# A change to a kernel

A Trainium2 kernel in raw Bass. Each change is traced through the code before it is run; then its result is given, and at the end why.

## The inputs

The reference program's inputs, by name, type and shape:

~~~text
x: float32 [6250, 256]
src: int32 [200000]
dst: int32 [200000]
L0_gnn_W: float32 [4, 256, 64]
L0_gnn_a_src: float32 [4, 64]
L0_gnn_a_dst: float32 [4, 64]
L0_mix_Wqkv: float32 [256, 768]
L0_mix_Wout: float32 [256, 256]
L0_mix_gamma: float32 [256]
L0_ffn_W_gat: float32 [256, 16]
L0_ffn_att_src: float32 [4, 4]
L0_ffn_att_dst: float32 [4, 4]
L0_ffn_b_gat: float32 [16]
L0_ffn_ln_gamma: float32 [16]
L0_ffn_ln_beta: float32 [16]
L0_ffn_W1: float32 [4, 256, 512]
L0_ffn_b1: float32 [4, 512]
L0_ffn_W2: float32 [4, 512, 256]
L0_ffn_b2: float32 [4, 256]
L0_ffn_edge_index: int32 [2, 131072]
~~~

## The kernel

This version passes the check below. Parts that the changes do not touch are left out, as marked.

~~~python
from contextlib import ExitStack, contextmanager
import concourse.bass as bass
from concourse import mybir
ALU = mybir.AluOpType
ACT = mybir.ActivationFunctionType
AX = mybir.AxisListType
F32 = mybir.dt.float32
I32 = mybir.dt.int32
BF16 = mybir.dt.bfloat16
P = 128
N = 6250
D = 256
H = 4
# ... lines 14 to 33 left out
LOT = 8
BIG = 1.0e38
EPS = 1e-5
FIRST_UNITS = 192
# ... lines 38 to 41 left out
ROWS = H * (BUNDLE + 1)
# ... lines 43 to 48 left out
        self.chunks = chunks
# ... lines 50 to 56 left out
        self.tag, self.chunks, self.grid, self.slope = tag, chunks, grid, slope
# ... lines 58 to 61 left out
    def __init__(self, engine, sem, start=0):
        self.engine, self.sem, self.n = engine, sem, start
# ... lines 64 to 69 left out
        self.dve, self.link = dve, link
# ... lines 71 to 97 left out
def bcast(ap, shape):
    return ap.to_broadcast(shape)
# ... lines 100 to 103 left out
        def sem(name):
            held.append(s.enter_context(nc.semaphore(name)))
            return held[-1]
# ... lines 107 to 117 left out
        ctx.enter_context(nc.allow_non_contiguous_dma(reason="small tables"))
# ... lines 119 to 182 left out
        def sb(name, shape, dt=F32):
            return ctx.enter_context(nc.sbuf_tensor(name, shape, dt))
# ... lines 185 to 188 left out
        self.ident = sb("identity", [P, P])
        self.ones = sb("ones", [P, P])
        self.before = sb("before", [P, P])
# ... lines 192 to 194 left out
        self.spread = sb("x1_mean_and_inverse_root_of_variance", [P, TILES, 2])
# ... lines 196 to 201 left out
def constants(nc, c, sem):
    made_iota, cs = sem("made_iota"), sem("const_step")
    with nc.sbuf_tensor("shifted_row", [P, P], I32) as shr, nc.sbuf_tensor("shifted_col", [P, 1], I32) as shc, \
            nc.sbuf_tensor("shifted_row_f", [P, P], F32) as shrf, nc.sbuf_tensor("shifted_col_f", [P, 1], F32) as shcf, \
# ... lines 206 to 242 left out
def nodes_and_keys(nc, c, sem, d, x, gw, gas, gad, wqkv, src, dst, edges, rows, window_ends, KM, gnn, ffn):
    GT = 7
    GROUPS = TILES // GT
    RING = 4
# ... lines 247 to 251 left out
    loaded, step, measured, rooted, ahead = (sem("in_" + n) for n in ("weights_in", "step", "measured", "rooted", "xn_ready"))
    turned, copied, projected, taken_z, taken_k = (sem("in_" + n) for n in ("turned", "copied", "projected", "z_taken", "k_taken"))
# ... lines 254 to 258 left out
    with ExitStack() as s:
        def sb(name, shape, dt=F32):
            return s.enter_context(nc.sbuf_tensor(name, shape, dt))
        X = sb("in_x", [P, 2, GT, D])
        XT = sb("in_xn_transposed", [P, RING, 2, P])
# ... lines 264 to 281 left out
        HALF = sb("edges_half_under_window", [P, TILES + 1])
# ... lines 283 to 296 left out
        PT = s.enter_context(nc.psum_tensor("ps_in_turn", [P, 2, 512], F32))
        PZ = s.enter_context(nc.psum_tensor("ps_in_z", [P, 2, 512], F32))
        PK = s.enter_context(nc.psum_tensor("ps_in_k", [P, 2, 512], F32))
        ps = s.enter_context(nc.psum_tensor("edges_ps", [P, 2, 512], F32))
# ... lines 301 to 303 left out
        at = {}
# ... lines 305 to 479 left out
        def _(sp):
# ... lines 481 to 520 left out
            for q in range(RING):
                count = 16 * len(range(q, TILES, RING))
# ... lines 523 to 528 left out
        def _(pe):
            def turn(v):
# ... lines 531 to 562 left out
        def _(act):
# ... lines 564 to 567 left out
            def copy(v):
                act.wait_ge(turned, v + 1)
                if v >= RING:
                    act.wait_ge(projected, v - RING + 1)
                    act.wait_ge(xt_stored[v % RING], 16 * (v // RING))
                act.copy(XT[:, v % RING, :, :], PT[:, v % 2, 0:D].rearrange("p (k i) -> p k i", k=2)).then_inc(copied, 1)
# ... lines 574 to 598 left out
class StepTables:
    def __init__(self, nc, kept, g):
        def keep(name, shape, dt=F32):
            return kept.enter_context(nc.sbuf_tensor(g.tag + name, shape, dt))
        self.dst = keep("_local_dst", [P, g.grid])
# ... lines 604 to 606 left out
def step_tables(nc, c, sem, d, g, e, window_hot, beside):
    t = g.tag
    B = g.blocks
    loaded, step, given, made = sem(t + "_rows_loaded"), sem(t + "_table_step"), sem(t + "_table_pe"), sem(t + "_step_iota")
# ... lines 611 to 614 left out
    turned, taken = sem(t + "_cols_turned"), sem(t + "_cols_taken")
    S, NB = BUNDLE, BUNDLES
    with ExitStack() as s:
        def sb(name, shape, dt=F32):
            return s.enter_context(nc.sbuf_tensor(t + name, shape, dt))
        R = sb("_pair_rows", [P, B, P, 2])
# ... lines 621 to 638 left out
        before = sb("_end_before", [1, 1])
# ... lines 640 to 653 left out
        ps = s.enter_context(nc.psum_tensor(t + "_table_ps", [P, 2, 512], F32))
        pt = s.enter_context(nc.psum_tensor(t + "_cols_ps", [P, 2, 512], F32))
        block = s.enter_context(nc.Block())
        first, last = ends[:, 0:B], ends[:, B:2 * B]
# ... lines 658 to 662 left out
        at = {}
# ... lines 664 to 801 left out
def edge_dst_scores(nc, c, sem, d, g, e, window_hot, beside, keep=None):
    t = g.tag
    S = 32
# ... lines 805 to 807 left out
    cleared, turned, kept, spread, taken, chain, split, onehot, looked, scored, apart, sp_apart = (sem(t + "_ed_" + n) for n in (
# ... lines 809 to 811 left out
        def sb(name, shape, dt=F32):
            return s.enter_context(nc.sbuf_tensor(t + name, shape, dt))
# ... lines 814 to 925 left out
class Mix:
    def __init__(self, nc, s, c, sem, d, x, wqkv, wout, gamma, key_max):
        def sb(name, shape, dt=F32):
            return s.enter_context(nc.sbuf_tensor("mix_" + name, shape, dt))
# ... lines 930 to 934 left out
        self.XT = sb("xn_transposed", [P, 3, 2, P])
# ... lines 936 to 948 left out
        ps = s.enter_context(nc.psum_tensor("mix_ps", [P, 2, 512], F32))
        self.PA, self.PB = ps[:, 0, :], ps[:, 1, :]
        (self.weights_in, self.step, self.spread, self.kv, self.shifted, self.expd, self.summed, self.kept) = (
            sem("ctx_" + n) for n in ("weights_in", "step", "spread", "kv", "shifted", "exp", "summed", "kept"))
        self.maxed, self.totalled, self.inverted, self.sampled, self.scaled = (
            sem("mix_q_" + n) for n in ("maxed", "totalled", "inverted", "sampled", "scaled"))
# ... lines 955 to 971 left out
        first = self.KEYS // 13
# ... lines 973 to 1164 left out
def stream(nc, kept, c, sem, d, g, e, x, wqkv, wout, gamma, key_max):
    t = g.tag
    S, NB = BUNDLE, BUNDLES
    F = g.width + 1
    BUF = 4
    PIECE = S // 2
    LOW = 32
    GAP = P - 1 + LOW
    AT_ONCE = BUNDLES_AT_ONCE
# ... lines 1174 to 1185 left out
    cleared, packed, es_turned, scanned, lined, line_taken, line_scanned, carried, carry_taken, shifted = (
        sem(t + "_" + n) for n in ("rows_cleared", "scores_packed", "scores_turned", "runs_scanned", "line_made", "line_taken",
                                   "line_scanned", "carried", "carry_taken", "scores_shifted"))
    rows_weighed, w_turned, weighed, dipped, faded, link_step, onehot = (
        sem(t + "_" + n) for n in ("rows_weighed", "weights_turned", "weighed", "fade_rows", "faded", "score_step", "onehot"))
    scaled, scaled_too, multiplied, added, rescaled, zeroed, made = (
        sem(t + "_" + n) for n in ("rows_scaled", "rows_scaled_too", "step_summed", "step_added", "sums_rescaled", "sums_zeroed",
                                   "selectors_made"))
    with ExitStack() as s2:
        def sb(name, shape, dt=F32):
            return s2.enter_context(nc.sbuf_tensor(t + name, shape, dt))
        G = sb("_gathered", [P, 2, S, g.row + H])
        ZW = sb("_scaled", [P, BUF, g.row])
        OH = sb("_dst_onehot", [P, 2, PIECE, P])
        RR = sb("_resets_of_rows", [ROWS, 2, AT_ONCE, P + 1])
# ... lines 1201 to 1203 left out
        ES = sb("_scores", [P, H, S + 1])
        X = sb("_run_maximum", [ROWS, GAP + P])
# ... lines 1206 to 1208 left out
        MF = sb("_maximum_until", [ROWS, P])
        MB = sb("_maximum", [ROWS, P])
        AR = sb("_score_rows_shifted", [ROWS, P + 1])
        WR = sb("_weight_rows", [ROWS, P + 1])
# ... lines 1213 to 1215 left out
        W = sb("_edge_weights", [P, 2, H, S + 1])
        ps = s2.enter_context(nc.psum_tensor(t + "_step_ps", [P, BUF, 512], F32))
        pq = s2.enter_context(nc.psum_tensor(t + "_score_ps", [P, 2, 512], F32))
        p_row, p_line, p_car = pq[0:ROWS, 0, 0:P], pq[0:LOW + 1, 1, 0:ROWS], pq[0:ROWS, 1, ROWS:ROWS + 2]
        p_w, p_f = pq[:, 0, P:P + ROWS], pq[:, 1, ROWS + 2:ROWS + 2 + H]
# ... lines 1221 to 1309 left out
        def _(pe):
            def turn_scores(j):
# ... lines 1312 to 1315 left out
                pe.transpose(p_row, ES[:].rearrange("p h u -> p (h u)"), c.ident[:]).then_inc(es_turned, 1)
            def make_line(j):
# ... lines 1318 to 1323 left out
                pe.matmul(p_line, X[:, P - 1:P + LOW], c.ident[0:ROWS, 0:ROWS], start=True, stop=True).then_inc(lined, 1)
# ... lines 1325 to 1329 left out
            def turn_weights(j):
                pe.wait_ge(rows_weighed, j + 1)
                if j:
                    pe.wait_ge(weighed, j)
                pe.transpose(p_w, WR[:, 0:P], c.ident[0:ROWS, 0:ROWS]).then_inc(w_turned, 1)
# ... lines 1335 to 1338 left out
                pe.matmul(p_f, FO[:, j % 2, :], DT[:], start=True, stop=True).then_inc(faded, 1)
            def multiply(i, u):
                st = i * S + u
                if by_dve[u]:
                    pe.wait_ge(scaled, on_dve[st + 1])
# ... lines 1344 to 1347 left out
                if u % PIECE == 0:
                    pe.wait_ge(onehot, st // PIECE + 1)
                pe.matmul(ps[:, st % BUF, 0:g.row], OH[:, st // PIECE % 2, u % PIECE, :], ZW[:, st % BUF, :],
                          start=True, stop=True).then_inc(multiplied, 1)
# ... lines 1352 to 1370 left out
        def _(dve):
            link = Chain(dve, link_step)
            def hot(piece):
                if piece >= 2:
                    dve.wait_ge(multiplied, (piece - 1) * PIECE)
                cut = slice(piece * PIECE, (piece + 1) * PIECE)
                dve.tensor_tensor(OH[:, piece % 2], bcast(e.dst[:, cut].unsqueeze(2), [P, PIECE, P]),
                                  bcast(c.row[:].unsqueeze(1), [P, PIECE, P]), ALU.is_equal).then_inc(onehot, 1)
            def pack(j):
# ... lines 1380 to 1385 left out
                dve.scalar_tensor_tensor(ES[:, :, 0:S], SS[:], g.slope, SS[:], ALU.mult, ALU.max).then_inc(packed, 1)
# ... lines 1387 to 1397 left out
            def scan_line(j):
# ... lines 1399 to 1406 left out
                dve.tensor_tensor_scan(RT[LOW:LOW + 1, 0:LINE][:, ::-1], WL[LOW:LOW + 1, n, 0:LINE][:, ::-1],
                                       LN[LOW:LOW + 1, :][:, ::-1], -BIG, ALU.add, ALU.max).then_inc(line_scanned, 1)
                link(dve.tensor_copy(by_head(LN[0:1, 0:ROWS])[:, :, 0:1], by_head(RT[0:1, 2:2 + ROWS])[:, :, S:S + 1]))
            def shift(j):
# ... lines 1411 to 1418 left out
                dve.tensor_tensor(AR[:, 0:P], p_row, MB[:], ALU.subtract).then_inc(shifted, 1)
                link(dve.tensor_tensor(AR[:, P:P + 1], CAR[:, 0:1], MB[:, 0:1], ALU.subtract))
                dve.tensor_scalar(AR[:, P:P + 1], AR[:, P:P + 1], 0.0, None, ALU.min).then_inc(shifted, 1)
            def fade_rows(j):
                dve.wait_ge(rows_weighed, j + 1)
                if j:
                    dve.wait_ge(faded, j)
                dve.scalar_tensor_tensor(DT[:], B4[0:ROWS, :], WR[:, P:P + 1], B4[0:ROWS, :], ALU.mult, ALU.subtract
                                         ).then_inc(dipped, 1)
            def scale(i, u):
                st = i * S + u
                if u == 2:
                    dve.wait_ge(weighed, i + 1)
                if st >= BUF:
                    dve.wait_ge(multiplied, st - (BUF - 1))
                dve.tensor_tensor(ZW[:, st % BUF, :].rearrange("p (h f) -> p h f", h=H),
                                  G[:, i % 2, u, 0:g.row].rearrange("p (h f) -> p h f", h=H),
                                  bcast(W[:, i % 2, :, u].unsqueeze(2), [P, H, F]), ALU.mult).then_inc(scaled, 1)
            def of_window(w):
                return ACC[:, bass.ds(w, 1), :].rearrange("p w f -> p (w f)")
            def rescale(i, w):
                dve.wait_ge(faded, i + 1)
# ... lines 1441 to 1445 left out
            def add(st, w):
                dve.wait_ge(multiplied, st + 1)
# ... lines 1448 to 1450 left out
                dve.tensor_tensor(to, to, ps[:, st % BUF, 0:g.row], ALU.add).then_inc(added, 1)
            dve.memset(RR[:], -BIG).then_inc(cleared, 1)
            dve.memset(ES[:], 0.0).then_inc(zeroed, 1)
            dve.memset(X[:], 0.0).then_inc(zeroed, 1)
            dve.memset(LN[:], -BIG).then_inc(zeroed, 1)
# ... lines 1456 to 1512 left out
class SortedRows:
    def __init__(self, nc, kept):
        def keep(name, shape, dt=F32):
            return kept.enter_context(nc.sbuf_tensor("edges_" + name, shape, dt))
        self.keys = keep("sorted", [P, WIDE])
        self.unit = keep("unit_place", [P, UNITS], I32)
class UnitScatter:
    def __init__(self, c, d, rows):
        self.keys, self.unit, self.done, self.first = rows.keys, rows.unit, 0, 0
# ... lines 1522 to 1525 left out
    def share(self, pool, n):
        for u in range(self.done, self.done + n):
            lot, v = u // LOT, u - self.first
            if lot >= 2:
                pool.wait_ge(self.scattered[(lot - 2) % 3], 16 * LOT * ((lot - 2) // 3 + 1))
            pool.indirect_dma_start(
                out=self.out, out_offset=bass.IndirectOffsetOnAxis(ap=self.unit[:, v:v + 1], axis=0),
                in_=self.keys[:, v * UNIT:(v + 1) * UNIT], in_offset=None, bounds_check=ROOM - 1,
                oob_is_err=False).then_inc(self.scattered[lot % 3], 16)
# ... lines 1535 to 1550 left out
        self.keys, self.unit, self.first = keys, unit, FIRST_UNITS
        sp.dma_start(keys[:], self.late_keys).then_inc(self.late_loaded, 16)
        sp.dma_start(unit[:], self.late_unit).then_inc(self.late_loaded, 16)
    def beside_nodes(self, pool, x_out):
        pool.wait_ge(self.late_loaded, 32)
        while self.done < UNITS:
            lot = (self.done - FIRST_UNITS) // LOT
            if lot >= 3:
                pool.wait_ge(x_out, (lot - 1) // 2)
            self.share(pool, min(LOT, UNITS - self.done))
        self.landed(pool)
class ChunkTables:
    def __init__(self, nc, kept, g):
        def keep(name, shape, dt=F32):
            return kept.enter_context(nc.sbuf_tensor(g.tag + name, shape, dt))
        self.dst = keep("_local_dst", [P, g.grid])
# ... lines 1567 to 1569 left out
        self.last = keep("_last_chunk_of_window", [1, TILES], I32)
        self.last_bundle = keep("_last_bundle_of_window", [1, TILES], I32)
        self.last_place = keep("_place_in_last_bundle", [1, TILES], I32)
def chunk_tables(nc, c, sem, d, g, e, window_ends, window_hot):
    t = g.tag
    B = g.grid // P
    loaded, step, made, given, turned, taken, line_stored, line_in, stored = (sem(t + n) for n in (
        "_keys_loaded", "_table_step", "_chunk_iota", "_table_pe", "_cols_turned", "_cols_taken", "_line_stored", "_line_in",
        "_marks_stored"))
    with ExitStack() as s:
        def sb(name, shape, dt=F32):
            return s.enter_context(nc.sbuf_tensor(t + name, shape, dt))
# ... lines 1582 to 1596 left out
        ps = s.enter_context(nc.psum_tensor(t + "_table_ps", [P, 512], F32))
# ... lines 1598 to 1605 left out
        at = {}
# ... lines 1607 to 1665 left out
        def _(pe):
            pe.wait_ge(step, at["windows"])
            pe.transpose(ps[0:B, 0:P], wchunk[:], c.ident[:]).then_inc(given, 1)
# ... lines 1669 to 1673 left out
class EdgeGather:
    def __init__(self, nc, kept, c, d, g, e):
        self.rows, self.src, self.chunks, self.done = d[g.tag + "_rows"], e.src, g.chunks, 0
        self.out = kept.enter_context(nc.sbuf_tensor(g.tag + "_gathered", [P, GATHERED, SPAN, 20], F32))
        self.got = [c.held.enter_context(nc.semaphore("%s_rows_got%d" % (g.tag, k))) for k in range(GATHERED)]
    def ahead(self, pool, looked):
        for lot in range(AHEAD // LOT):
            if lot >= 2:
                pool.wait_ge(looked, 2 * (lot - 1))
            self.share(pool, LOT)
    def share(self, pool, n, scaled=None):
        end = min(self.chunks, self.done + n)
        for k in range(self.done, end):
            j, u = divmod(k, SPAN)
            if j >= GATHERED and u == 0:
                pool.wait_ge(scaled, j - GATHERED + 1)
# ... lines 1690 to 1695 left out
class Experts:
# ... lines 1697 to 1700 left out
    def __init__(self, nc, s, c, sem, d, w1, b1, w2, b2):
        def sb(name, shape, dt=F32):
            return s.enter_context(nc.sbuf_tensor("exp_" + name, shape, dt))
        E, HC, GT = self.E, self.HC, self.GT
        self.c, self.d, self.given = c, d, (w1, b1, w2, b2)
        self.W1 = sb("w1", [P, E, 2, self.HID])
        self.W2 = sb("w2", [P, E, HC, D])
        self.B1 = sb("b1", [P, E, HC])
        self.B2 = sb("b2", [P, E, D])
        self.X = sb("x", [P, 2, GT, D])
        self.XN = sb("xn", [P, GT, D])
# ... lines 1712 to 1720 stand in the diff
        self.stored = [sem("exp_stored%d" % k) for k in range(4)]
        steps, before = [], None
        for q in range(self.tiles(0)):
            steps.append(("turn", 0, 0, q))
        for i in range(self.GROUPS):
            for e in range(E):
                for q in range(HC):
                    steps.append(("up", i, e, q))
                    if before is not None and q < self.tiles(before[0]):
                        steps.append(("down",) + before + (q,))
                    if e == 2 and q < self.tiles(i + 1):
                        steps.append(("turn", i + 1, 0, q))
                before = (i, e)
        for q in range(self.tiles(before[0])):
            steps.append(("down",) + before + (q,))
        self.steps, count, self.number = steps, {"turn": 0, "up": 0, "down": 0}, {}
        for step in steps:
            self.number[step] = count[step[0]]
            count[step[0]] += 1
    def tiles(self, i):
        return max(0, min(self.GT, TILES - i * self.GT))
    def part(self, j, late):
        per = self.EARLY + self.LATE
        if j * per >= len(self.steps):
            return []
        first = j * per + late * self.EARLY
# ... lines 1747 to 1750 left out
    def load_weights(self, sp):
        w1, b1, w2, b2 = self.given
        self.load(sp, 0)
        sp.dma_start(self.B2[:], b2.partition_broadcast(P)).then_inc(self.w_in, 16)
        sp.dma_start(self.B1[:], b1.rearrange("e (c i) -> i e c", c=self.HC)).then_inc(self.w_in, 16)
        sp.dma_start(self.W1[:], w1.rearrange("e (k i) h -> i e k h", k=2)).then_inc(self.w_in, 16)
        sp.dma_start(self.W2[:], w2.rearrange("e (c i) o -> i e c o", c=self.HC)).then_inc(self.w_in, 16)
    def load(self, sp, i):
        if i >= 2:
            sp.wait_ge(self.made, (i - 1) * self.GT)
        n, v = self.tiles(i), i * self.GT
        sp.dma_start(self.X[:, i % 2, 0:n, :], self.d["x1"][v * P:(v + n) * P, :].rearrange("(t i) d -> i t d", i=P)
                     ).then_inc(self.x_in[i % 2], 16)
    def sync(self, sp, j, late):
        for step in self.part(j, late):
            kind, i, e, q = step
            if kind == "turn" and q == 0 and i + 1 < self.GROUPS:
                self.load(sp, i + 1)
            if kind == "down":
                m, v = self.number[step], i * self.GT + q
                sp.wait_ge(self.taken, m + 1)
                sp.dma_start(self.d["expert_rows"][v * P:(v + 1) * P, e, :], self.O[:, m % 4, :]).then_inc(self.stored[m % 4], 16)
# ... lines 1773 to 1775 left out
    def lead(self, j):
        kinds = [kind for kind, *_ in self.part(j, 0)[0:2]]
        return kinds.index("turn") if "turn" in kinds else len(kinds)
    def tensor(self, pe, steps):
        for step in steps:
            kind, i, e, q = step
            n = self.number[step]
            if kind == "turn":
                pe.wait_ge(self.made, n + 1)
                if n:
                    pe.wait_ge(self.copied, n)
                for k in range(2):
                    last = pe.transpose(self.PT[:, k * P:(k + 1) * P], self.XN[:, q, k * P:(k + 1) * P], self.c.ident[:])
                last.then_inc(self.turned, 1)
            if kind == "up":
                w = self.tiles(i) * P
                if n == 0:
                    pe.wait_ge(self.w_in, 64)
                if e == 0 and q == 0:
                    pe.wait_ge(self.copied, self.number["turn", i, 0, self.tiles(i) - 1] + 1)
                if n:
                    pe.wait_ge(self.gelu, n)
                for k in range(2):
                    last = pe.matmul(self.PH[:, 0:w], self.W1[:, e, k, q * P:(q + 1) * P], self.XT[:, i % 2, k, 0:w],
                                     start=k == 0, stop=k == 1)
                last.then_inc(self.hidden, 1)
            if kind == "down":
                pe.wait_ge(self.gelu, self.number["up", i, e, self.HC - 1] + 1)
# ... lines 1804 to 1810 stand in the diff
        for step in self.part(j, late):
            kind, i, e, q = step
            n = self.number[step]
            if kind == "turn":
# ... lines 1815 to 1821 stand in the diff
                unit = i * self.E + e
                if unit >= 2:
                    old = divmod(unit - 2, self.E)
                    act.wait_ge(self.product, self.number[("down",) + old + (self.tiles(old[0]) - 1,)] + 1)
                if n == 0:
                    act.wait_ge(self.w_in, 64)
                act.wait_ge(self.hidden, n + 1)
                act.activation(self.HT[:, e % 2, q, 0:w], self.PH[:, 0:w], ACT.Gelu, bias=self.B1[:, e, q:q + 1]
                               ).then_inc(self.gelu, 1)
    def vector(self, dve, j, late):
        for step in self.part(j, late):
            kind, i, e, q = step
            n = self.number[step]
            if kind == "turn":
                v = i * self.GT + q
                mv = self.c.spread[:, v, :]
                dve.wait_ge(self.x_in[i % 2], 16 * (i // 2 + 1))
                if i:
                    dve.wait_ge(self.turned, self.number["turn", i - 1, 0, q] + 1)
                dve.tensor_scalar(self.XN[:, q, :], self.X[:, i % 2, q, :], mv[:, 0:1], mv[:, 1:2], ALU.subtract, ALU.mult
                                  ).then_inc(self.made, 1)
            if kind == "down":
                dve.wait_ge(self.product, n + 1)
                if n >= 4:
# ... lines 1846 to 1876 stand in the diff
        MF = sb("_maximum_until", [P, P])
        MB = sb("_maximum", [P, P])
        AR = sb("_score_rows_shifted", [P, P])
        XE = sb("_maximum_at_ends", [P, P])
# ... lines 1881 to 1886 stand in the diff
        THERE = sb("_missing", [P, H, S])
        XC = sb("_chunk_maximum", [P, H, S + 1])
        CF = sb("_chunk_maximum_until", [P, H, S + 1])
        CB = sb("_chunk_maximum_of_window", [P, 2, H, S + 1])
        FA = sb("_fade_arguments", [P, H, S + 1])
        FX = sb("_fades", [P, H, S + 1])
        CS = sb("_chunk_sums", [P, SUMS, S + 1])
# ... lines 1894 to 1909 stand in the diff
            return slice(k * HALF + 1, (k + 1) * HALF + 1)
        @block.sync
        def _(sp):
            def resets(j):
                n = j % 2
                if j >= 2:
                    sp.wait_ge(shifted, 2 * (j - 1))
                for h in range(H):
                    sp.dma_start(RR[h * S:(h + 1) * S, n].rearrange("u k e -> u (k e)"),
                                 d[t + "_resets"][j * S:(j + 1) * S].rearrange("u k e -> u (k e)")).then_inc(resets_in[n], 16)
            def keep_states(j):
                sp.wait_ge(state_kept, j + 1)
# ... lines 1922 to 1924 left out
            experts.load_weights(sp)
            sp.wait_ge(empty_made, 1)
            sp.dma_start(d[t + "_states"][NB, :, 0, :], EMPTY[:]).then_inc(empty_stored, 16)
            for j in range(NB):
                if j + 1 < NB:
                    resets(j + 1)
                experts.sync(sp, j, 0)
                experts.sync(sp, j, 1)
# ... lines 1933 to 1935 left out
            experts.sync(sp, NB, 0)
# ... lines 1937 to 1939 left out
            experts.stored_all(sp)
        @block.gpsimd
        def _(pool):
            gather.share(pool, g.chunks, scaled)
        @block.tensor
        def _(pe):
            def bundle(j, first):
                experts.tensor(pe, experts.part(j, 0)[:experts.lead(j)])
# ... lines 1948 to 1974 stand in the diff
        @block.scalar
        def _(act):
            def fade(j):
                act.wait_ge(aligned, j + 1)
                act.activation(FX[:], FA[:], ACT.Exp).then_inc(faded, 1)
            def copy_states(j):
                n = j % 2
                act.wait_ge(state_summed, j + 1)
                if j >= 2:
                    act.wait_ge(states_stored[n], 16 * (j // 2))
                act.copy(STATES[:, n, :, 0:SUMS].rearrange("p u x -> p x u"), SC[:, n, :, 1:S + 1])
                act.copy(STATES[:, n, :, SUMS:COLS].rearrange("p u x -> p x u"), CB[:, n, :, 1:S + 1]).then_inc(state_kept, 1)
            def spread_marks(j):
                marks, nexts = e.same[:, j, 0:S + 1], e.same[:, j, 1:S + 2]
                if j:
                    act.wait_ge(combined, j)
                else:
                    act.wait_ge(ready, 1)
                act.activation(RF[:, 0], bcast(marks.unsqueeze(1), [P, H, S + 1]), ACT.Identity, scale=BIG, bias=LOW[:, 0:1])
                act.activation(RF[:, 1], bcast(nexts.unsqueeze(1), [P, H, S + 1]), ACT.Identity, scale=BIG, bias=LOW[:, 0:1])
                act.copy(KEEP[:], bcast(marks.unsqueeze(1), [P, SUMS, S + 1])).then_inc(spread, 1)
            for j in range(NB):
                experts.scalar(act, j, 0)
                act.wait_ge(shifted, 2 * (j + 1))
                if j:
                    act.wait_ge(w_turned, j)
                act.activation(WR[:], AR[:], ACT.Exp).then_inc(rows_weighed, 1)
                if j:
                    fade(j - 1)
# ... lines 2004 to 2014 stand in the diff
                    copy_states(j - 1)
                spread_marks(j)
            experts.scalar(act, NB, 0)
            fade(NB - 1)
            copy_states(NB - 1)
        @block.vector
        def _(dve):
# ... lines 2022 to 2031 stand in the diff
                dve.wait_ge(gather.got[slot], 16 * S * (j // GATHERED + 1))
                link(dve.tensor_tensor(SS[:], G[:, slot, :, 16:20].rearrange("p u h -> p h u"),
                                       e.ed[:, j * S:(j + 1) * S, :].rearrange("p u h -> p h u"), ALU.add))
                if j:
                    dve.wait_ge(e_turned, j)
                dve.scalar_tensor_tensor(ES[:], SS[:], g.slope, SS[:], ALU.mult, ALU.max).then_inc(packed, 1)
            def shift(j):
# ... lines 2039 to 2049 stand in the diff
            def scale(j):
# ... lines 2051 to 2068 stand in the diff
                                                  half_sums(k)[:, :, SUMS:COLS].rearrange("p u h -> p h u"),
                                                  ALU.mult, ALU.add))
                link(dve.tensor_copy(XC[:, :, 0], CB[:, 1 - n, :, S]))
                link(dve.tensor_tensor_scan(flat(CF[:]), flat(RF[:, 0]), flat(XC[:]), -BIG, ALU.add, ALU.max))
                link(dve.tensor_tensor_scan(flat(CB[:, n])[:, ::-1], flat(RF[:, 1])[:, ::-1], flat(CF[:])[:, ::-1], -BIG,
                                            ALU.add, ALU.max))
                if j:
                    dve.wait_ge(faded, j)
                dve.tensor_tensor(FA[:], XC[:], CB[:, n], ALU.subtract).then_inc(aligned, 1)
            def combine(j):
                n = j % 2
                dve.wait_ge(faded, j + 1)
                for k in range(2):
                    link(dve.tensor_tensor(CS[:, :, later(k)].rearrange("p (h f) u -> p u h f", f=F),
                                           half_sums(k)[:, :, 0:SUMS].rearrange("p u (h f) -> p u h f", f=F),
                                           bcast(FX[:, :, later(k)].rearrange("p h u -> p u h").unsqueeze(3), [P, HALF, H, F]),
                                           ALU.mult))
                link(dve.tensor_tensor(CS[:, :, 0].rearrange("p (h f) -> p h f", f=F),
                                       SC[:, 1 - n, :, S].rearrange("p (h f) -> p h f", f=F),
                                       bcast(FX[:, :, 0].unsqueeze(2), [P, H, F]), ALU.mult))
                dve.tensor_tensor_scan(flat(SC[:, n]), flat(KEEP[:]), flat(CS[:]), 0.0, ALU.mult, ALU.add
                                       ).then_inc(state_summed, 1)
                dve.wait_ge(state_summed, j + 1)
                dve.sem_inc(combined, 1)
            link(dve.memset(LOW[:], -BIG))
            dve.sem_inc(ready, 1)
            link(dve.memset(CB[:, 1], -BIG))
            link(dve.memset(SC[:, 1], 0.0))
            link(dve.memset(EMPTY[:, 0:SUMS], 0.0))
            link(dve.memset(EMPTY[:, SUMS:COLS], -BIG))
            dve.sem_inc(empty_made, 1)
            for j in range(NB):
                pack(j)
                if j:
                    align(j - 1)
                shift(j)
# ... lines 2105 to 2116 stand in the diff
            dve.wait_ge(state_kept, NB)
    return ACC
def join_own_edges(nc, c, sem, d, g, e, ACC, sums):
    t = g.tag
    NB, S = g.chunks // SPAN, SPAN
    E, F = 4, 5
    SUMS = H * F
    COLS = SUMS + H
# ... lines 2125 to 2127 left out
    with ExitStack() as s2:
        def sb(name, shape, dt=F32):
            return s2.enter_context(nc.sbuf_tensor(t + name, shape, dt))
        HR = sb("_own_rows", [P, TILES, SUMS])
        FIN = sb("_window_states", [P, TILES, COLS])
# ... lines 2133 to 2135 left out
        block = s2.enter_context(nc.Block())
        def final_states(queue, engine, first, past):
            for w0 in range(first, past, 7):
                _, bundles = nc.values_load_multi_w_load_instructions(
                    e.last_bundle[0:1, w0:w0 + 7], engines=[engine], min_val=0, max_val=NB,
                    skip_runtime_bounds_check_because="counts of chunks passed")
# ... lines 2142 to 2159 left out
        def _(dve):
# ... lines 2161 to 2167 left out
            dve.tensor_tensor(DX[:, 1], OWN[:], TOP[:], ALU.subtract).then_inc(done, 1)
# ... lines 2169 to 2177 left out
def nodes_between(nc, c, sem, d, acc, wgat, fas, fad, scatter):
    W = D // H
# ... lines 2180 to 2182 left out
    BANKS = 4
    assert GROUPS * GT == TILES and GROUPS % 2 == 1
    step, loaded, made, x_out, turned, copied, projected, scored, rows_out = (
        sem("mid_" + n) for n in ("step", "loaded", "xn", "x1", "turned", "copied", "projected", "scored", "rows_out"))
# ... lines 2187 to 2199 left out
    with ExitStack() as s:
        def sb(name, shape, dt=F32):
            return s.enter_context(nc.sbuf_tensor("mid_" + name, shape, dt))
# ... lines 2203 to 2208 left out
        XT = sb("xn_turned", [P, BANKS, D])
# ... lines 2210 to 2215 left out
        PT = s.enter_context(nc.psum_tensor("mid_turn_ps", [P, BANKS, 512], F32))
        PH = s.enter_context(nc.psum_tensor("mid_h_ps", [P, BANKS, 512], F32))
        block = s.enter_context(nc.Block())
        at = {}
# ... lines 2220 to 2291 left out
        def _(pe):
            pe.wait_ge(step, at["w"])
            def turn(i, n, q, first):
                v = i * GT + q
                pe.wait_ge(made, v + 1)
                if not (first and q < BANKS):
                    pe.wait_ge(copied, v + (1 - last_user(q)))
# ... lines 2299 to 2301 left out
            def project(i, n, q, first):
                v = i * GT + q
                pe.wait_ge(copied, v + 1)
# ... lines 2305 to 2320 left out
        def _(act):
            score = c.score[:].rearrange("p a hi par h -> p a (hi par) h")
            def copy(i, n, q, first):
                v = i * GT + q
                act.wait_ge(turned, v + 1)
                if not (first and q < BANKS):
                    act.wait_ge(projected, v + (1 - last_user(q)))
                act.copy(XT[:, q % BANKS, :], PT[:, q % BANKS, 0:D]).then_inc(copied, 1)
            def take(i, n, q, early):
# ... lines 2330 to 2332 left out
                act.copy(score[:, :, bass.ds(v, 1), :].rearrange("p a w h -> p a (w h)"),
                         PH[:, q % BANKS, 16:24].rearrange("p (a h) -> p a h", a=2)).then_inc(scored, 1)
                if q == 0 and not early:
                    act.wait_ge(h_stored[n], x_count(i, n))
                act.copy(HO[:, n, q, :], PH[:, q % BANKS, 0:20]).then_inc(rows_out, 1)
# ... lines 2338 to 2349 left out
def gates(nc, c, sem, acc, gate, bgat, lng, lnb):
    step, loaded, rooted, expd = sem("gate_step"), sem("gate_loaded"), sem("gate_rooted"), sem("gate_exp")
    E = 4
    with ExitStack() as s:
        def sb(name, shape):
            return s.enter_context(nc.sbuf_tensor("gate_" + name, shape, F32))
# ... lines 2356 to 2366 left out
        at = {}
# ... lines 2368 to 2411 left out
        def _(act):
# ... lines 2413 to 2416 left out
            act.wait_ge(step, at["shifted"])
            act.activation(SC[:], SC[:], ACT.Exp).then_inc(expd, 1)
class ExpertSums:
    E, GT, RING, OUT = 4, 4, 6, 3
    GROUPS = -(-TILES // GT)
    def __init__(self, nc, kept, c, d):
        def sem(name):
            return c.held.enter_context(nc.semaphore("sum_" + name))
        self.d = d
        self.Y = kept.enter_context(nc.sbuf_tensor("sum_expert_rows", [P, self.RING, self.GT, self.E, D], F32))
        self.X = kept.enter_context(nc.sbuf_tensor("sum_x", [P, self.RING, self.GT, D], F32))
# ... lines 2428 to 2430 left out
    def tiles(self, i):
        return min(self.GT, TILES - i * self.GT)
# ... lines 2433 to 2435 left out
        n, first, end = i % self.RING, i * self.GT * P, min((i + 1) * self.GT, TILES) * P
# ... lines 2437 to 2442 left out
def weigh_experts(nc, c, sums, out, gate):
    E, GT, GROUPS, RING, OUT = sums.E, sums.GT, sums.GROUPS, sums.RING, sums.OUT
    with ExitStack() as s:
        O = s.enter_context(nc.sbuf_tensor("sum_out", [P, OUT, GT, D], F32))
# ... lines 2447 to 2452 left out
        def _(dve):
            for i in range(GROUPS):
# ... lines 2455 to 2458 left out
                for e in range(E):
                    for q in range(sums.tiles(i)):
                        v = i * GT + q
                        if e:
                            dve.wait_ge(sums.added, sums.done(i) + (e - 1) * sums.tiles(i) + q + 1)
# ... lines 2464 to 2467 left out
        def _(act):
            for i in range(GROUPS):
# ... lines 2470 to 2474 left out
                else:
                    act.dma_start(out[first:N, :], O[0:LAST, m, 0, :]).then_inc(sums.stored[m], 16)
# ... lines 2477 to 2500 left out
~~~

## The check

Each version is built for the chip and then run in the instruction-level simulator with its race detector on. The run must end, and the outputs must be finite and agree with the reference within bounds. A version can fail by a data race, a semaphore race, a deadlock, NaN or inf, wrong values, a read of memory that it has not written, or a refusal by the build. The simulator fills memory that was never written with NaN and refuses most reads of bytes that still belong to an earlier tile.

## Change 1, to the kernel above

~~~diff
--- before.py
+++ after.py
@@ -1712,9 +1712,10 @@
         self.XT = sb("xn_turned", [P, 2, 2, GT * P])
         self.HT = sb("hidden", [P, 2, HC, GT * P])
         self.O = sb("out", [P, 4, D])
-        self.PT = s.enter_context(nc.psum_tensor("exp_turn_ps", [P, 512], F32))
+        turn = s.enter_context(nc.psum_tensor("exp_turn_ps", [P, 512], F32))
+        self.PT, self.spare = turn[:, 0:D], turn[:, D:512]
         self.PH = s.enter_context(nc.psum_tensor("exp_hidden_ps", [P, 512], F32))
-        self.PO = s.enter_context(nc.psum_tensor("exp_out_ps", [P, 2, 512], F32))
+        self.PO = s.enter_context(nc.psum_tensor("exp_out_ps", [P, 2, D], F32))
         self.w_in, self.made, self.turned, self.copied, self.hidden, self.gelu, self.product, self.taken = (
             sem("exp_" + n) for n in ("weights_in", "xn", "turned", "copied", "hidden", "gelu", "product", "taken"))
         self.x_in = [sem("exp_x_in%d" % k) for k in range(2)]
@@ -1804,7 +1805,7 @@
                 if n >= 2:
                     pe.wait_ge(self.taken, n - 1)
                 for h in range(self.HC):
-                    last = pe.matmul(self.PO[:, n % 2, 0:D], self.HT[:, e % 2, h, q * P:(q + 1) * P], self.W2[:, e, h, :],
+                    last = pe.matmul(self.PO[:, n % 2, :], self.HT[:, e % 2, h, q * P:(q + 1) * P], self.W2[:, e, h, :],
                                      start=h == 0, stop=h == self.HC - 1)
                 last.then_inc(self.product, 1)
     def scalar(self, act, j, late):
@@ -1815,7 +1816,7 @@
                 act.wait_ge(self.turned, n + 1)
                 if i >= 2:
                     act.wait_ge(self.hidden, self.number["up", i - 2, self.E - 1, self.HC - 1] + 1)
-                act.copy(self.XT[:, i % 2, :, q * P:(q + 1) * P], self.PT[:, 0:D].rearrange("p (k i) -> p k i", k=2)
+                act.copy(self.XT[:, i % 2, :, q * P:(q + 1) * P], self.PT.rearrange("p (k i) -> p k i", k=2)
                          ).then_inc(self.copied, 1)
             if kind == "up":
                 w = self.tiles(i) * P
@@ -1846,31 +1847,36 @@
                     dve.wait_ge(self.stored[n % 4], 16 * (n // 4))
                 if n == 0:
                     dve.wait_ge(self.w_in, 64)
-                dve.tensor_tensor(self.O[:, n % 4, :], self.PO[:, n % 2, 0:D], self.B2[:, e, :], ALU.add).then_inc(self.taken, 1)
+                dve.tensor_tensor(self.O[:, n % 4, :], self.PO[:, n % 2, :], self.B2[:, e, :], ALU.add).then_inc(self.taken, 1)
 def edge_stream(nc, kept, c, sem, d, g, e, gather, w1, b1, w2, b2):
     t = g.tag
     NB = g.chunks // SPAN
     S, HALF, PIECE = SPAN, SPAN // 2, SPAN // 4
+    BANK = 7
+    BANKS = -(-S // BANK)
+    PARTS = 3
     E, F = 4, 5
     R = H * S
     SUMS = H * F
     COLS = SUMS + H
-    assert NB * S == g.chunks and R == P
+    THIN = PARTS * COLS
+    assert NB * S == g.chunks and R == P and BANK * THIN <= 512 and (S - (BANKS - 1) * BANK) * THIN + P <= 512
     ACC = kept.enter_context(nc.sbuf_tensor(t + "_sums", [P, TILES, SUMS], F32))
     resets_in = [sem("%s_resets_in%d" % (t, k)) for k in range(2)]
     ready, link_step, packed, e_turned, shifted, rows_weighed, w_turned, weighed, scaled, joined = (sem(t + n) for n in (
         "_ready", "_stream_step", "_scores_packed", "_scores_turned", "_scores_shifted", "_rows_weighed", "_weights_turned",
         "_weighed", "_rows_scaled", "_columns_joined"))
-    onehot, multiplied, spread, aligned, faded, combined, state_summed, state_kept = (sem(t + n) for n in (
-        "_onehot", "_chunks_summed", "_marks_spread", "_states_aligned", "_states_faded", "_states_combined", "_states_summed",
-        "_states_kept"))
+    onehot, multiplied, spread, aligned, faded, combined, state_summed, state_kept, split, gathered_up = (
+        sem(t + n) for n in (
+            "_onehot", "_chunks_summed", "_marks_spread", "_states_aligned", "_states_faded", "_states_combined",
+            "_states_summed", "_states_kept", "_rows_split", "_parts_summed"))
     states_stored = [sem("%s_states_stored%d" % (t, k)) for k in range(2)]
     empty_made, empty_stored = sem(t + "_empty_made"), sem(t + "_empty_stored")
     with ExitStack() as s2:
         def sb(name, shape, dt=F32):
             return s2.enter_context(nc.sbuf_tensor(t + name, shape, dt))
         G = gather.out
-        OH = sb("_dst_onehot", [P, 2, PIECE, P])
+        OH = sb("_dst_onehot", [P, 4, PIECE, P], BF16)
         RR = sb("_resets_of_rows", [P, 2, 2, P])
         SS = sb("_score_sums", [P, H, S])
         ES = sb("_scores", [P, H, S])
@@ -1881,6 +1887,8 @@
         WR = sb("_weight_rows", [P, P])
         W = sb("_edge_weights", [P, H, S])
         ZW = sb("_scaled", [P, S, COLS])
+        ZP = sb("_scaled_parts", [P, S, PARTS, COLS], BF16)
+        CH = sb("_chunk_totals", [P, S, COLS])
         LOW = sb("_big", [P, 1])
         RF = sb("_chunk_resets", [P, 2, H, S + 1])
         KEEP = sb("_chunk_keep", [P, SUMS, S + 1])
@@ -1894,16 +1902,20 @@
         SC = sb("_window_sums", [P, 2, SUMS, S + 1])
         STATES = sb("_states", [P, 2, S, COLS])
         EMPTY = sb("_empty_state", [P, COLS])
-        p_row = s2.enter_context(nc.psum_tensor(t + "_row_ps", [P, 512], F32))
-        p_w = s2.enter_context(nc.psum_tensor(t + "_weight_ps", [P, 512], F32))
-        p_x = p_w[:, P:2 * P]
-        ps = s2.enter_context(nc.psum_tensor(t + "_sum_ps", [P, 2, 512], F32))
+        ps = s2.enter_context(nc.psum_tensor(t + "_sum_ps", [P, BANKS, 512], F32))
+        p_row = ps[:, BANKS - 1, 512 - P:512]
         experts = Experts(nc, s2, c, sem, d, w1, b1, w2, b2)
+        p_w, p_x = experts.spare[:, 0:P], experts.spare[:, P:2 * P]
         block = s2.enter_context(nc.Block())
         def flat(ap):
             return ap.rearrange("p a b -> p (a b)")
+        def bank(b):
+            return range(b * BANK, min(S, (b + 1) * BANK))
+        def chunk_parts(u):
+            at = u % BANK * THIN
+            return ps[:, u // BANK, at:at + THIN]
         def half_sums(k):
-            return ps[:, k, 0:HALF * COLS].rearrange("p (u x) -> p u x", x=COLS)
+            return CH[:, of_half(k), :]
         def of_half(k):
             return slice(k * HALF, (k + 1) * HALF)
         def later(k):
@@ -1948,27 +1960,25 @@
                 pe.wait_ge(packed, j + 1)
                 if not first:
                     pe.wait_ge(shifted, j * 2)
-                pe.transpose(p_row[:, 0:P], ES[:].rearrange("p h u -> p (h u)"), c.ident[:]).then_inc(e_turned, 1)
+                pe.transpose(p_row, ES[:].rearrange("p h u -> p (h u)"), c.ident[:]).then_inc(e_turned, 1)
                 experts.tensor(pe, experts.part(j, 0)[experts.lead(j):])
                 pe.wait_ge(rows_weighed, j + 1)
                 pe.wait_ge(shifted, j * 2 + 2)
                 if not first:
                     pe.wait_ge(weighed, j)
                     pe.wait_ge(joined, j)
-                pe.transpose(p_w[:, 0:P], WR[:], c.ident[:])
+                pe.transpose(p_w, WR[:], c.ident[:])
                 pe.transpose(p_x, XE[:], c.ident[:]).then_inc(w_turned, 1)
                 experts.tensor(pe, experts.part(j, 1))
-                pe.wait_ge(scaled, j + 1)
-                pe.wait_ge(joined, j + 1)
-                for u in range(S):
-                    if u % PIECE == 0:
-                        pe.wait_ge(onehot, j * 4 + (u // PIECE + 1))
-                    if u == 0 and not first:
-                        pe.wait_ge(combined, j)
-                    last = pe.matmul(ps[:, u // HALF, u % HALF * COLS:(u % HALF + 1) * COLS],
-                                     OH[:, u // PIECE % 2, u % PIECE, :], ZW[:, u, :], start=True, stop=True)
-                    if u % PIECE == PIECE - 1:
-                        last.then_inc(multiplied, 1)
+                pe.wait_ge(onehot, j * 4 + 4)
+                pe.wait_ge(split, j + 1)
+                if not first:
+                    pe.wait_ge(gathered_up, j * BANKS)
+                for b in range(BANKS):
+                    for u in bank(b):
+                        last = pe.matmul(chunk_parts(u), OH[:, u // PIECE, u % PIECE, :],
+                                         ZP[:, u].rearrange("p q x -> p (q x)"), start=True, stop=True)
+                    last.then_inc(multiplied, 1)
             for j in range(NB):
                 bundle(j, j == 0)
             experts.tensor(pe, experts.part(NB, 0))
@@ -2004,11 +2014,11 @@
                 act.wait_ge(w_turned, j + 1)
                 if j:
                     act.wait_ge(scaled, j)
-                act.copy(W[:].rearrange("p h u -> p (h u)"), p_w[:, 0:P]).then_inc(weighed, 1)
+                act.copy(W[:].rearrange("p h u -> p (h u)"), p_w).then_inc(weighed, 1)
                 if j:
-                    act.wait_ge(multiplied, 4 * j)
+                    act.wait_ge(split, j)
                 act.copy(ZW[:, :, 0:SUMS].rearrange("p u (h f) -> p u h f", f=F)[:, :, :, E],
-                         p_w[:, 0:P].rearrange("p (h u) -> p u h", h=H))
+                         p_w.rearrange("p (h u) -> p u h", h=H))
                 act.copy(ZW[:, :, SUMS:COLS], p_x.rearrange("p (h u) -> p u h", h=H)).then_inc(joined, 1)
                 experts.scalar(act, j, 1)
                 if j:
@@ -2022,10 +2032,10 @@
             link = Chain(dve, link_step)
             def hot(j, q):
                 piece = j * 4 + q
-                if piece >= 2:
-                    dve.wait_ge(multiplied, piece - 1)
+                if j:
+                    dve.wait_ge(multiplied, BANKS * j)
                 cut = slice(piece * PIECE, (piece + 1) * PIECE)
-                dve.tensor_tensor(OH[:, q % 2], bcast(e.dst[:, cut].unsqueeze(2), [P, PIECE, P]),
+                dve.tensor_tensor(OH[:, q], bcast(e.dst[:, cut].unsqueeze(2), [P, PIECE, P]),
                                   bcast(c.row[:].unsqueeze(1), [P, PIECE, P]), ALU.is_equal).then_inc(onehot, 1)
             def pack(j):
                 slot = j % GATHERED
@@ -2039,11 +2049,11 @@
                 n = j % 2
                 dve.wait_ge(resets_in[n], 64 * (j // 2 + 1))
                 dve.wait_ge(e_turned, j + 1)
-                link(dve.tensor_tensor_scan(MF[:], RR[:, n, 0, :], p_row[:, 0:P], -BIG, ALU.add, ALU.max))
+                link(dve.tensor_tensor_scan(MF[:], RR[:, n, 0, :], p_row, -BIG, ALU.add, ALU.max))
                 if j:
                     dve.wait_ge(rows_weighed, j)
                 link(dve.tensor_tensor_scan(MB[:, ::-1], RR[:, n, 1, ::-1], MF[:, ::-1], -BIG, ALU.add, ALU.max))
-                dve.tensor_tensor(AR[:], p_row[:, 0:P], MB[:], ALU.subtract).then_inc(shifted, 1)
+                dve.tensor_tensor(AR[:], p_row, MB[:], ALU.subtract).then_inc(shifted, 1)
                 if j:
                     dve.wait_ge(w_turned, j)
                 dve.scalar_tensor_tensor(XE[:], RR[:, n, 1, :], 0.0, MB[:], ALU.is_lt, ALU.mult).then_inc(shifted, 1)
@@ -2051,18 +2061,35 @@
                 slot = j % GATHERED
                 dve.wait_ge(weighed, j + 1)
                 if j:
-                    dve.wait_ge(multiplied, 4 * j)
+                    dve.wait_ge(split, j)
                 dve.tensor_tensor(ZW[:, :, 0:SUMS].rearrange("p u (h f) -> p u h f", f=F)[:, :, :, 0:E],
                                   G[:, slot, :, 0:16].rearrange("p u (h f) -> p u h f", f=E),
                                   bcast(W[:].rearrange("p h u -> p u h").unsqueeze(3), [P, S, H, E]), ALU.mult
                                   ).then_inc(scaled, 1)
+            def split_rows(j):
+                dve.wait_ge(joined, j + 1)
+                dve.wait_ge(scaled, j + 1)
+                if j:
+                    dve.wait_ge(multiplied, BANKS * j)
+                link(dve.tensor_copy(ZP[:, :, 0, :], ZW[:]))
+                link(dve.tensor_tensor(ZW[:], ZW[:], ZP[:, :, 0, :], ALU.subtract))
+                link(dve.tensor_copy(ZP[:, :, 1, :], ZW[:]))
+                dve.tensor_tensor(ZP[:, :, 2, :], ZW[:], ZP[:, :, 1, :], ALU.subtract).then_inc(split, 1)
+            def add_parts(j):
+                for b in range(BANKS):
+                    us = bank(b)
+                    dve.wait_ge(multiplied, j * BANKS + b + 1)
+                    dve.tensor_reduce(CH[:, us.start:us.stop, :],
+                                      ps[:, b, 0:len(us) * THIN].rearrange("p (u q x) -> p u x q", q=PARTS, x=COLS),
+                                      AX.X, ALU.add).then_inc(gathered_up, 1)
             def align(j):
                 n = j % 2
+                add_parts(j)
+                dve.wait_ge(gathered_up, (j + 1) * BANKS)
                 dve.wait_ge(spread, j + 1)
                 if j >= 2:
                     dve.wait_ge(state_kept, j - 1)
                 for k in range(2):
-                    dve.wait_ge(multiplied, 4 * j + 2 * k + 2)
                     there = half_sums(k)[:, :, 0:SUMS].rearrange("p u (h f) -> p h u f", f=F)[:, :, :, E]
                     link(dve.tensor_scalar(THERE[:, :, of_half(k)], there, 0.5, 1.0, ALU.is_gt, ALU.subtract))
                     link(dve.scalar_tensor_tensor(XC[:, :, later(k)], THERE[:, :, of_half(k)], BIG,
@@ -2105,12 +2132,11 @@
                 experts.vector(dve, j, 0)
                 if j:
                     combine(j - 1)
-                hot(j, 0)
-                hot(j, 1)
+                for q in range(4):
+                    hot(j, q)
                 scale(j)
+                split_rows(j)
                 experts.vector(dve, j, 1)
-                hot(j, 2)
-                hot(j, 3)
             align(NB - 1)
             experts.vector(dve, NB, 0)
             combine(NB - 1)
~~~

### Trace

1. The diff, in order.
 - `PT` becomes columns 0:256 of `exp_turn_ps`; `spare` becomes columns 256:512 of the same bank.
 - `PO` shrinks from `[P, 2, 512]` to `[P, 2, D]`; its matmul and its reader lose the `0:D` index.
 - Constants `BANK`=7, `BANKS`, `PARTS`=3, `THIN`; new semaphores `split`, `gathered_up`.
 - `OH` becomes four BF16 pieces; `ZP` (BF16) and `CH` are new.
 - `ps` becomes `[P, BANKS, 512]`; `p_row` moves into its last bank; `p_w`, `p_x` move into `spare`; `half_sums` reads `CH`.
 - PE: one wait for four pieces, then `split`, `gathered_up`; `multiplied` now counts `BANKS` per bundle.
 - ACT: reuse of `ZW` waits on `split`.
 - DVE: `hot`, `shift`, `scale` adjusted; `split_rows`, `add_parts` added; the loop is reordered.

2. Shapes. R = H*S = 128 gives S=32; COLS=24, THIN=72, BANKS=5. Seven chunks take 504 of 512 columns. The last bank has four chunks, 288 columns, and `p_row` at 384:512, so the assert holds (288+128=416). Each matmul stays in one bank. PSUM: old 1+1+2+1+1+2 = 8 banks; new turn 1, hidden 1, out 1 (2*256*4 = 2048 bytes), sums 5, again 8. It fits.

3. SBUF. `OH` was 2*8*128*4 = 8192 bytes and is 4*8*128*2 = 8192. `ZP` adds 32*72*2 = 4608, `CH` 32*24*4 = 3072. The total cannot be formed from the printed lines.

4. Does the split deliver the right values? `ZP` part 0 is `ZW` rounded to BF16, `ZW` becomes the remainder, part 1 rounds that, part 2 holds the rest. Each link is chained on DVE. With a 0/1 one-hot, three products sum back to near-fp32. BF16 has fp32's exponent range, so a maximum of order 1e38 does not overflow. `add_parts` views `(u q x)` as `u x q` and reduces the three parts in F32 into `CH[:, us, :]`. All 32 chunks of `CH` are written before `align` waits `(j+1)*BANKS`. Closed.

5. Can the counts deadlock? j=0: PE needs onehot 4 and split 1; DVE gives both in trip 0; PE raises `multiplied` to 5. j=1: DVE `pack(1)`, then `align(0)` waits 1..5, raising `gathered_up` to 5; `hot(1, q)` waits 5, already met; PE waits `gathered_up` 5, and split 2. Last: `align(NB-1)` waits `multiplied` NB*5, reached by PE's last bundle. There is no cycle.

6. `ZW` reuse: ACT waits `split` j before writing the E column and `p_x` columns; `split_rows(j)` waits `joined` j+1 and `scaled` j+1 before reading. The last reader of `ZW` is the instruction that increments `split`. `ZP` and `OH` are rewritten after `multiplied` 5j. Closed.

7. `spare` shares a bank with `PT`. Can PE write `PT` while ACT reads `p_w` or `p_x`? A turn in `part(j, 1)` follows the `p_x` transpose on PE, but waits `made`, which DVE raises in `experts.vector(dve, j, 1)`, now after `split_rows(j)` has waited `joined` j+1. ACT's last read of `p_x` raises that. In the other direction, PE writes `p_w` only after `rows_weighed` j+1, which ACT issues behind its `PT` copies of `part(j, 0)` and of `part(j-1, 1)`. The Trainium skill's PSUM page gives that engine a strict FIFO queue. This sharing is closed by `dve.wait_ge(joined, j + 1)`.

8. `PO`: both slots now lie in one 2 KiB bank. Is the write of one ordered against the read of the other? Take n=2: PE waits `taken` >= 1, so only product 0 has been taken. It then starts matmuls into `PO[:, 0, :]`. DVE may at that moment run the `tensor_tensor` for n=1, reading `PO[:, 1, :]`, raised by `product` 2. Nothing makes PE wait for `taken` 2. For n=1 there is no `taken` wait at all, while DVE reads product 0. For n=7 the wait is `taken` 6, leaving product 6 unread. Other waits of the expert steps on the path: `gelu` for the unit's last `up`, which is ACT, met once per unit; consecutive downs q and q+1 of a unit sit close together, with at most one or two other steps between, whose waits are on `gelu`, `made` or `copied`, none on `taken`.
 The addresses are disjoint, columns 0:256 and 256:512, but the bank and all four quadrants are the same. The Trainium skill's PSUM page says a TensorE write and a VectorE access in one bank and quadrant at once raise PSUM_COLLISION, disjoint columns included, and asks for guarding by bank. Formerly `[P, 2, 512]` gave each slot its own bank, and the `n - 1` wait sufficed. Now a pair is unordered.

9. `p_row` in bank 4 of `ps`: the same question. In trip j, DVE runs `pack(j)`, then `align(j-1)`, whose `add_parts(j-1)` ends by reading `ps[:, 4, 0:288]`, then `shift(j)`. PE in bundle j waits `packed` j+1 and `shifted` 2j (from trip j-1), then writes `p_row` in bank 4. Take j=1: `packed` 2 comes from `pack(1)`, ahead of `add_parts(0)`; `shifted` 2 is long past. After its 32 matmuls PE may run the lead steps, then transpose into bank 4 while DVE is still reducing banks 0 to 4. `gathered_up` is waited on only before the multiplications. This is a second unordered pair. The reverse, matmuls into bank 4 against the `p_row` reads of `shift(j)`, closes by `pe.wait_ge(shifted, j * 2 + 2)`.

10. Banks 0 to 3: PE writes bank b+1 while DVE reduces bank b, different banks; reuse waits `gathered_up` j*5. All accumulation groups in `ps` are single start/stop matmuls, so clearing bits in the bank costs nothing. In `PO`, the second group's start clears bits of a group that is already complete. Values would be right if accesses never met.

11. Weighing. Shapes, counts, arithmetic and the `spare` sharing hold. Two places let TensorE write a bank that VectorE is reading with no semaphore between: `PO` at nearly every consecutive down, and `p_row` against `add_parts` in every bundle after the first. The absence of order is there on every schedule, and actual overlap is likely for `PO`. The remaining doubt is whether the detector counts disjoint columns in one bank. The forecast is a PSUM bank conflict, on `PO` or `p_row`.

Verdict before the run: it fails with a data race (chance of passing: 17 in 100).

### Result

The version failed with a data race.

~~~text
PsumBankConflict: PSUM bank conflict (core 0): DVE READ(exp_out_ps) and the earlier PE WRITE(exp_out_ps) both use PSUM bank 7, partitions 0-31, and nothing orders them: the earlier instruction is PE instruction #6605 and engine DVE is only synchronized with PE instructions through #6599.
Prior Instruction I-56394 :  PE Matmult out=[dt.float32@exp_out_ps_set+256:[[512, 128], [1, 256]]] in=[dt.float32@exp_w2_set+768:[[4096, 128], [1, 256]], dt.float32@exp_hidden_set+1664:[[4096, 128], [1, 128]]] start_tensor_calc=False stop_tensor_calc=True tile_size=(128, 128) tile_position=(0, 0)  update:S[exp_product]++1
Current Instruction I-61545 : DVE TensorTensor wait:S[exp_weights_in]>=64 out=[dt.float32@exp_out_set:[[1024, 128], [1, 256]]] in=[dt.float32@exp_out_ps_set:[[512, 128], [1, 256]], dt.float32@exp_b2_set:[[1024, 128], [1, 256]]] op=AluOpType.add  update:S[exp_taken]++1
~~~

## Trying a fix

Step 8 names this fault: PE #6605 writes `PO` slot 1 (`+256`, product 1) while DVE, synchronized through #6599, reads slot 0 for product 0, both in bank 7. Step 9's `p_row` pair is the same slip. Each PE write must wait for the bank's previous read.

~~~diff
--- before.py
+++ after.py
@@ -1803,6 +1803,6 @@
             if kind == "down":
                 pe.wait_ge(self.gelu, self.number["up", i, e, self.HC - 1] + 1)
-                if n >= 2:
-                    pe.wait_ge(self.taken, n - 1)
+                if n:
+                    pe.wait_ge(self.taken, n)
                 for h in range(self.HC):
                     last = pe.matmul(self.PO[:, n % 2, :], self.HT[:, e % 2, h, q * P:(q + 1) * P], self.W2[:, e, h, :],
@@ -1961,4 +1961,5 @@
                 if not first:
                     pe.wait_ge(shifted, j * 2)
+                    pe.wait_ge(gathered_up, j * BANKS)
                 pe.transpose(p_row, ES[:].rearrange("p h u -> p (h u)"), c.ident[:]).then_inc(e_turned, 1)
                 experts.tensor(pe, experts.part(j, 0)[experts.lead(j):])
~~~

`taken` n orders product n after the read of product n-1; `gathered_up` puts `p_row` after the reductions of bank 4. The risk is deadlock: two downs ahead of `p_row` would block, but an `up` separates downs and the lead holds at most two steps. DVE reaches `align(j-1)` without needing bundle j's `p_row`. No storage is added. A fault hidden so far, or values, leaves some doubt; passing is likely. Chance of passing: 83 in 100.

The patched version passed the check.

The run confirms that the patched version passes; it was not run on a chip. The patch cures the fault. It gives up the overlap of TensorE writing one `PO` slot while VectorE reads the other. The `p_row` wait was not tested alone, so no run proves that it is needed; the code does. The later `gathered_up` wait before the multiplications is now redundant.

## Why change 1 failed

The deciding rule is the PSUM page's: bank and quadrant count, even for disjoint columns. Before the change `[P, 2, 512]` gave each slot its own bank, so a wait two products back sufficed, and `p_row` had a bank apart from the sums. On a chip the page predicts PSUM_COLLISION, and mostly wrong data for the reader, when the two accesses overlap in time.

The trace in hindsight. The forecast was right; step 8 decided it: "For n=1 there is no `taken` wait at all".

False in step 8: "For n=7 the wait is `taken` 6, leaving product 6 unread". The message's strides give four tiles a group, so n=4 to 7 are issued at `e == 2`, with a `turn` after each. The turn before n=7 waits `made`, which DVE raises after `taken` 7, so product 6 has been read.

False in step 11: "at nearly every consecutive down". In a group followed by a full group of four tiles those turns order 4 of 16 pairs; the last of the 49 tiles stands alone in its group, so the group before it has one such turn.

Step 9's `p_row` pair is unordered in the code, but no run reported it; the patched version orders it. The result settles step 11's doubt: disjoint columns count.

To carry over. When a change puts two PSUM buffers, or two slots of one, into the same bank and quadrant, check whether the waits order every access of one engine to either against the accesses of the other engines to the other; disjoint columns do not help, and a wait two slots back does not suffice by itself.
